# A change to a kernel

A Trainium2 kernel in raw Bass. Each change is traced through the code before it is run; then its result is given, and at the end why.

## The inputs

From the reference program:

~~~python
kernel_name = 'mk_lm_tower_d1_tok_ids256_r4_9eec68'
~~~

The reference program's inputs, by name, type and shape:

~~~text
x: int32 [32, 512]
L0_tok_emb1: float32 [128, 64]
L0_tok_emb2: float32 [128, 64]
L0_tok_W: float32 [64, 128]
L0_tok_b: float32 [64]
L0_attn_Wq: float32 [64, 256]
L0_attn_Wk: float32 [64, 256]
L0_attn_Wv: float32 [64, 256]
L0_attn_Wo: float32 [256, 64]
L0_attn_bo: float32 [64]
L0_ffn_weight: float32 [64, 64]
L0_ffn_bias: float32 [64]
~~~

## The kernel

This version passes the check below. Parts that the changes do not touch are left out, as marked.

~~~python
from contextlib import ExitStack
import concourse.bass as bass
from concourse import mybir
ALU = mybir.AluOpType
ACT = mybir.ActivationFunctionType
AX_X = mybir.AxisListType.X
F32 = mybir.dt.float32
F32R = mybir.dt.float32r
BF16 = mybir.dt.bfloat16
I32 = mybir.dt.int32
P = 128
BATCH, SEQ, C = 32, 512, 64
CODES = 128
H, D = 8, 32
HG = 4
GROUPS = H // HG
T = SEQ // P
SCALE = float(D) ** -0.5
EPS = 1e-5
SLOPES = [2.0 ** -(h + 1) for h in range(H)]
MASKED = -3.0e38
SHIFT = CODES.bit_length() - 1
QK_ROWS = 3 * D
ALIBI_ROWS = QK_ROWS + 2
ALL_ROWS = ALIBI_ROWS + 2
PAIR_BANKS = 5
UNIT_BANKS = 2 * PAIR_BANKS
STEPS = GROUPS * UNIT_BANKS
LAG = 15
STACK_DMAS = HG * 3
def bank_blocks(k):
    if k == 4:
        return [(0, 2, 0), (1, 2, 2 * P)]
    if k % 2 == 0:
        return [(k // 2, 4, 0)]
    return [(k // 2, 3, 0), (k // 2, 1, 3 * P)]
def block_place(h, extent):
    for k in range(PAIR_BANKS):
        for hh, e, col in bank_blocks(k):
            if hh == h and e == extent:
                return k, col
def build(nc, x, emb1, emb2, tok_w, tok_b, wq, wk, wv, wo, bo, ffn_w, ffn_b, out):
    codes_dram = nc.dram_tensor("codes_scratch", (2, BATCH * SEQ), BF16, kind="Internal").ap()
    out_rows = out.rearrange("b (t p) c -> b p t c", p=P)
    with ExitStack() as ctx:
        def sb(name, shape, dt=F32):
            return ctx.enter_context(nc.sbuf_tensor(name, shape, dt))
        def bank(name, dt=F32):
            return ctx.enter_context(nc.psum_tensor(name, [P, 512], dt))
        def sem(name):
            return ctx.enter_context(nc.semaphore(name))
        h_all = sb("h_all", [P, BATCH, T, C])
        stack = [sb(f"stack{i}", [P, 2, H, SEQ], F32R) for i in range(2)]
        probs = sb("probs", [P, GROUPS, 2, PAIR_BANKS, 512])
        values = [sb(f"values{i}", [P, T, H, D]) for i in range(2)]
        nat = [sb(f"nat{g}", [P, 4, SEQ], F32R) for g in range(GROUPS)]
        xs = [sb(f"xs{i}", [P, SEQ], F32R) for i in range(2)]
        x2 = sb("x2", [P, T, 2, C])
# ... lines 59 to 72 left out
        ffn_b_bc = sb("ffn_b_bc", [P, C])
        tok_b_bc = sb("tok_b_bc", [P, C])
        ident = sb("ident", [P, P])
        ident_bf = sb("ident_bf", [P, P], BF16)
        causal = sb("causal", [P, P], BF16)
        ones = sb("ones", [P, D])
        eps = sb("eps", [P, 1])
        code_id = sb("code_id", [P, 1])
        neg_max = [sb(f"neg_max{g}", [P, HG * T]) for g in range(GROUPS)]
        nm_parts = [sb(f"nm_parts{g}", [P, 2, HG * T], F32R) for g in range(GROUPS)]
        nm_rows = [sb(f"nm_rows{g}", [2 * HG * T, P], F32R) for g in range(GROUPS)]
        bn1 = sb("bn1", [P, T, 6])
        bn2 = sb("bn2", [P, T, 6])
# ... lines 86 to 93 left out
        pos = probs[:, 0, 0, 2, :]
# ... lines 95 to 99 left out
        coef = probs[:, 0, 0, 4, C:C + 4 * H].rearrange("p (a h) -> p a h", a=4)
        tok = probs[:, 0, 1, 0, 0:P].bitcast(I32)
        tok_code = probs[:, 0, 1, 1, 0:2 * P].bitcast(I32).rearrange("p (e n) -> p e n", e=2)
        tok_f = probs[:, 0, 1, 2, 0:P]
        tok_bf = probs[:, 0, 1, 3, 0:P].bitcast(BF16).rearrange("p (e n) -> p e n", e=2)
        iota_i = probs[:, 0, 1, 4, :].bitcast(I32)
        code_bc = [probs[:, 1, 0, i, :].bitcast(BF16).rearrange("p (e n) -> p e n", e=2) for i in range(2)]
        onehot = [probs[:, 1, 1, i, :].bitcast(BF16).rearrange("p (e n) -> p e n", e=2) for i in range(2)]
        m_bank = [bank(f"m_bank{i}") for i in range(2)]
        s_bank = [bank(f"s_bank{i}") for i in range(2)]
        o_bank = bank("o_bank")
        l_bank = bank("l_bank")
# ... lines 112 to 115 left out
        const = sem("const")
        vconst = sem("vconst")
        pconst = sem("pconst")
        codes_stored = sem("codes_stored")
        code_loaded = [sem(f"code_loaded{i}") for i in range(2)]
        onehot_done = sem("onehot_done")
        emb_ready = sem("emb_ready")
        h_done = sem("h_done")
        x_ready = sem("x_ready")
        xt_ready = sem("xt_ready")
# ... lines 126 to 132 left out
        v_done = sem("v_done")
        m_ready = sem("m_ready")
        m_used = sem("m_used")
        nm_high = sem("nm_high")
        nm_split = sem("nm_split")
        nmt_ready = sem("nmt_ready")
        nm_row = sem("nm_row")
        nm_loaded = [sem(f"nm_loaded{g}") for g in range(GROUPS)]
        s_ready = sem("s_ready")
        exp_done = sem("exp_done")
        masked = sem("masked")
        mix_done = sem("mix_done")
        sum_log = sem("sum_log")
        inv_ready = sem("inv_ready")
        mixed_done = sem("mixed_done")
# ... lines 148 to 166 left out
        held = {e: sem(f"held_{n}") for n, e in (("sp", mybir.EngineType.SP), ("pool", mybir.EngineType.Pool),
                                                 ("dve", mybir.EngineType.DVE))}
        class Row:
            def __init__(self, b, parity, looped):
                self.b, self.parity, self.looped = b, parity, looped
            def has(self, d):
                return self.looped or 0 <= self.b + d < BATCH
            def par(self, d):
                return (self.parity + d) % 2
        def await_count(eng, semaphore, value):
            if not isinstance(value, int) or value > 0:
                eng.wait_ge(semaphore, value)
        def hold(eng):
            eng.sem_inc(held[eng.engine], 1)
        def over_rows(eng, iteration):
            for b in range(-2, 4):
                iteration(Row(b, b % 2, False))
            with eng.Fori(2, BATCH // 2 - 1) as pair:
                iteration(Row(2 * pair, 0, True))
                iteration(Row(2 * pair + 1, 1, True))
            for b in range(BATCH - 2, BATCH + 2):
                iteration(Row(b, b % 2, False))
        def weight_bank(row, r):
            return (-1, r + STEPS - LAG) if r < LAG else (0, r - LAG)
        A_QK = {2: 0, 4: 1, 6: 2, 10: 3}
        A_V = {12: 0, 16: 1}
        MIX = {7: (-1, 0, 0), 9: (-1, 0, 1), 11: (-1, 0, 2), 13: (-1, 0, 3),
               17: (-1, 1, 0), 19: (-1, 1, 1), 1: (-2, 1, 2), 3: (-2, 1, 3)}
        MAX_ROWS = {1: (-1, 1), 11: (0, 0)}
        NORM = {4: (-2, 1), 14: (-1, 0)}
        B_JOBS = {"max1": (-1, nm_row, 2, 2), "y": (-2, res_done, 1, 1), "max0": (0, nm_row, 2, 1),
                  "ft": (-2, ft_done, 1, 1), "fo": (-2, out_ready, 1, 1)}
        def await_b_bank(eng, row, job):
            names = list(B_JOBS)
            at = names.index(job)
            for back in range(1, 2 * len(names)):
                k = at - back
                name, shift = names[k % len(names)], k // len(names)
                d, semaphore, per_row, n = B_JOBS[name]
                if row.has(d + shift):
                    await_count(eng, semaphore, per_row * (row.b + d + shift) + n)
                    return
        block = ctx.enter_context(nc.Block())
        @block.sync
        def _(sp):
            sp.dma_start(tok, x.rearrange("b (q n) -> (b q) n", n=P)).then_inc(tok_loaded, 16)
            with nc.allow_non_contiguous_dma("weights and broadcasts, once"):
                for half in (0, C):
                    for n, w in enumerate((wq, wk, wv)):
                        sp.dma_start(stage[half:half + C, n * H * D:(n + 1) * H * D], w).then_inc(loaded, 16)
                sp.dma_start(wo_sb[:], wo.rearrange("(g p) c -> p g c", p=P)).then_inc(loaded, 16)
                sp.dma_start(emb_in[:, 0:C], emb1).then_inc(loaded, 16)
                sp.dma_start(emb_in[:, C:2 * C], emb2).then_inc(loaded, 16)
                sp.dma_start(tokw_in[0:C, :], tok_w).then_inc(loaded, 16)
                sp.dma_start(ffnw_in[0:C, :], ffn_w).then_inc(loaded, 16)
                for dst, src in ((bo_bc, bo), (ffn_b_bc, ffn_b), (tok_b_bc, tok_b)):
                    sp.dma_start(dst[:], src.partition_broadcast(P)).then_inc(loaded, 16)
                sp.wait_ge(vconst, 6)
                sp.dma_start(codes_dram.rearrange("e (p n) -> p e n", n=P), tok_bf).then_inc(codes_stored, 16)
                sp.wait_ge(codes_stored, 16)
                def load_codes(b, par):
                    sp.dma_start(code_bc[par],
                                 codes_dram[:, bass.ds(b * SEQ, SEQ)].partition_broadcast(P)
                                 ).then_inc(code_loaded[par], 16)
                for par in range(2):
                    load_codes(par, par)
                with sp.Fori(1, BATCH // 2) as pair:
                    for par in range(2):
                        sp.wait_ge(onehot_done, 2 * pair + par - 1)
                        load_codes(2 * pair + par, par)
            def load_max_rows(row, d, g):
                if row.has(d):
                    n = row.b + d
                    sp.wait_ge(nm_row, 2 * n + g + 1)
                    sp.dma_start(stack[row.par(d)][ALIBI_ROWS:ALL_ROWS, 0, g * HG:(g + 1) * HG, :].bitcast(F32),
                                 nm_rows[g][:].bitcast(F32)).then_inc(nm_loaded[g], 16)
            def load_stacks(row, g):
                if row.has(1):
                    n = row.b + 1
                    await_count(sp, s_ready, STEPS * (n - 2) + UNIT_BANKS * (g + 1))
                    hold(sp)
                    sp.wait_ge(qk_split, 4 * n + 2 * g + 2)
                    for j in range(HG):
                        for s, parts in enumerate((slice(0, 3, 2), slice(1, 3), slice(1, 4, 2))):
                            sp.dma_start(stack[row.par(1)][s * D:(s + 1) * D, :, g * HG + j, :].bitcast(F32),
                                         nat[g][j * D:(j + 1) * D, parts, :].bitcast(F32)).then_inc(stacked[g], 16)
            def iteration(row):
                load_max_rows(row, -1, 1)
                load_stacks(row, 0)
                load_max_rows(row, 0, 0)
                load_stacks(row, 1)
                if row.has(-2):
                    n = row.b - 2
                    sp.wait_ge(out_ready, n + 1)
                    sp.dma_start(out_rows[n] if isinstance(n, int) else
                                 out_rows[bass.ds(n, 1)].rearrange("o p t c -> (o p) t c"),
                                 out_sb[:]).then_inc(out_stored, 16)
            over_rows(sp, iteration)
            sp.wait_ge(out_stored, 16 * BATCH)
        @block.gpsimd
        def _(pool):
            count = [0]
            def step(ins):
                count[0] += 1
                ins.then_inc(const, 1)
                pool.wait_ge(const, count[0])
            step(pool.memset(ident[:], 0.0))
            step(pool.affine_select(out=ident[:], in_=ident[:], compare_op=ALU.not_equal, fill=1.0, base=0,
                                    pattern=[[-1, P]], channel_multiplier=1))
            step(pool.tensor_copy(ident_bf[:], ident[:]))
            step(pool.memset(causal[:], 0.0))
            step(pool.affine_select(out=causal[:], in_=causal[:], compare_op=ALU.is_ge, fill=MASKED, base=0,
                                    pattern=[[-1, P]], channel_multiplier=1))
# ... lines 280 to 296 left out
                                            fill=row_value, base=-(QK_ROWS + at), pattern=[[0, H]],
                                            channel_multiplier=1))
            assert count[0] == CONST_STEPS
            def diagonals(row, d, pair):
                if row.has(d):
                    n = row.b + d
                    g, half = divmod(pair, 2)
                    pool.wait_ge(exp_done, STEPS * n + PAIR_BANKS * (pair + 1))
                    hold(pool)
                    banks = probs[:, g, half, :, :]
                    for part, width in ((banks[:, :, 0:P], 5), (banks[:, 1:4:2, 3 * P:4 * P], 2),
                                        (banks[:, 4:5, 2 * P:3 * P], 1)):
                        ins = pool.affine_select(out=part, in_=part, compare_op=ALU.is_ge, fill=0.0, base=0,
                                                 pattern=[[0, width], [1, P]], channel_multiplier=-1)
                    ins.then_inc(masked, 1)
            def iteration(row):
                if row.has(-2):
                    n = row.b - 2
                    await_count(pool, res_done, n)
                    pool.wait_ge(h_done, BATCH)
                    pool.tensor_tensor(h_bo[:], h_all[:, n, :, :] if isinstance(n, int) else
                                       h_all[:, bass.ds(n, 1), :, :].rearrange("p o t c -> p (o t) c"),
                                       bo_bc[:, :].unsqueeze(1).broadcast_to([P, T, C]),
                                       ALU.add).then_inc(h_bo_ready, 1)
                diagonals(row, -1, 1)
                diagonals(row, -1, 2)
                if row.has(-2):
                    n = row.b - 2
                    pool.wait_ge(mv2_done, n + 1)
                    pool.tensor_tensor(centred2[:], ffn_in[:, :, 1, :],
                                       mv2[:, :, 0:1].broadcast_to([P, T, C]), ALU.subtract).then_inc(cen2_done, 1)
                    pool.wait_ge(cen2_done, n + 1)
                    pool.wait_ge(rstd2_done, n + 1)
                    await_count(pool, ft_ready, n)
                    pool.tensor_tensor(ffn_in[:, :, 0, :], centred2[:],
                                       rstd2[:, :].unsqueeze(2).broadcast_to([P, T, C]),
                                       ALU.mult).then_inc(x2_ready, 1)
                diagonals(row, -1, 3)
                if row.has(2):
                    n = row.b + 2
                    pool.wait_ge(mv1_done, n + 1)
                    pool.wait_ge(h_done, BATCH)
                    pool.tensor_tensor(centred[:], h_all[:, n, :, :] if isinstance(n, int) else
                                       h_all[:, bass.ds(n, 1), :, :].rearrange("p o t c -> p (o t) c"),
                                       mv1[:, :, 0:1].broadcast_to([P, T, C]), ALU.subtract).then_inc(cen1_done, 1)
                    pool.wait_ge(cen1_done, n + 1)
                    pool.wait_ge(rstd1_done, n + 1)
                    await_count(pool, xt_ready, n)
                    for copy in range(2):
                        ins = pool.tensor_tensor(x2[:, :, copy, :], centred[:],
                                                 rstd1[:, :].unsqueeze(2).broadcast_to([P, T, C]), ALU.mult)
                    ins.then_inc(x_ready, 1)
                diagonals(row, 0, 0)
            over_rows(pool, iteration)
        @block.scalar
        def _(act):
            def tanh_rows(b, par):
                act.wait_ge(emb_ready, b + 1)
                act.wait_ge(const, CONST_STEPS)
                dst = (h_all[:, b, :, :].rearrange("p t c -> p (t c)") if isinstance(b, int) else
                       h_all[:, bass.ds(b, 1), :, :].rearrange("p o t c -> p (o t c)"))
                act.activation(dst, m_bank[par][:, 0:T * C], ACT.Tanh).then_inc(h_done, 1)
            for par in range(2):
                tanh_rows(par, par)
            with act.Fori(1, BATCH // 2) as pair:
                for par in range(2):
                    tanh_rows(2 * pair + par, par)
            act.preload_act_table_set("natural_log_exp_and_others")
            def exp_bank(row, r):
                d, idx = weight_bank(row, r)
                if not row.has(d):
                    return
                n, g = row.b + d, idx // UNIT_BANKS
                half, k = divmod(idx % UNIT_BANKS, PAIR_BANKS)
                if idx % UNIT_BANKS == 0:
                    await_count(act, mix_done, 8 * (n - 1) + 4 * g + 4)
                act.wait_ge(s_ready, STEPS * n + idx + 1)
                act.activation(probs[:, g, half, k, :], s_bank[idx % 2][:], ACT.Exp).then_inc(exp_done, 1)
            def x_high(row):
                if row.has(1):
                    n = row.b + 1
                    act.wait_ge(xt_ready, n + 1)
                    await_count(act, v_ready, 2 * (n - 2) + 2)
                    act.copy(xs[row.par(1)][:], a_bank[:]).then_inc(xh_done, 1)
            def qk_high(row, c):
                if row.has(1):
                    n, g = row.b + 1, c // 2
                    await_count(act, stacked[g], 16 * STACK_DMAS * n)
                    act.wait_ge(qk_ready, 4 * n + c + 1)
                    if c % 2 == 0:
                        ins = act.mul(nat[g][:, 1, :], a_bank[:], SCALE)
                    else:
                        ins = act.copy(nat[g][:, 2, :], a_bank[:])
                    ins.then_inc(qk_hi, 1)
            def copy_values(row, c):
                if row.has(0):
                    await_count(act, mix_done, 8 * (row.b - 2) + 8)
                    act.wait_ge(v_ready, 2 * row.b + c + 1)
                    act.copy(values[row.par(0)][:, 2 * c:2 * c + 2, :, :],
                             a_bank[:].rearrange("p (t h d) -> p t h d", t=2, h=H)).then_inc(v_done, 1)
            def copy_max_rows(row, d, g):
                if row.has(d):
                    n = row.b + d
                    await_count(act, nm_loaded[g], 16 * n)
                    act.wait_ge(nmt_ready, 2 * n + g + 1)
                    act.copy(nm_rows[g][:], b_bank[0:2 * HG * T, 0:P]).then_inc(nm_row, 1)
            def invert_sums(row, d, g):
                if row.has(d):
                    n = row.b + d
                    act.wait_ge(mix_done, 8 * n + 4 * g + 4)
                    act.activation(log_sum[:], l_bank[:], ACT.Ln).then_inc(sum_log, 1)
                    await_count(act, mixed_done, 2 * n + g)
                    act.wait_ge(sum_log, 2 * n + g + 1)
                    act.activation(inv_sum[:], log_sum[:], ACT.Exp, scale=-1.0).then_inc(inv_ready, 1)
            def rsqrt(n, which, mv, mv_done, log_done, rstd, rstd_used, rstd_done):
                act.wait_ge(mv_done, n + 1)
                act.activation(logv[:, which, :].unsqueeze(2), mv[:, :, 1:2], ACT.Ln,
                               bias=eps[:, 0:1]).then_inc(log_done, 1)
                await_count(act, rstd_used, n)
                act.wait_ge(log_done, n + 1)
                act.activation(rstd[:], logv[:, which, :], ACT.Exp, scale=-0.5).then_inc(rstd_done, 1)
            def iteration(row):
                for r in range(STEPS):
                    if r == 1:
                        x_high(row)
                    if r - 1 in A_QK:
                        qk_high(row, A_QK[r - 1])
                    if r - 1 in A_V:
                        copy_values(row, A_V[r - 1])
                    if r - 1 in MAX_ROWS:
                        copy_max_rows(row, *MAX_ROWS[r - 1])
                    if r in NORM:
                        invert_sums(row, *NORM[r])
                    if r == 10 and row.has(-2):
                        rsqrt(row.b - 2, 1, mv2, mv2_done, log2_done, rstd2, x2_ready, rstd2_done)
                    if r == 14 and row.has(2):
                        rsqrt(row.b + 2, 0, mv1, mv1_done, log1_done, rstd1, x_ready, rstd1_done)
                    if r == 15 and row.has(-2):
                        n = row.b - 2
                        await_count(act, fo_ready, n)
                        act.wait_ge(ft_ready, n + 1)
                        act.copy(ffn_in_t[:], b_bank[:]).then_inc(ft_done, 1)
                    exp_bank(row, r)
            over_rows(act, iteration)
        @block.vector
        def _(dve):
            count = [0]
            def step(ins):
                count[0] += 1
                ins.then_inc(vconst, 1)
                dve.wait_ge(vconst, count[0])
# ... lines 448 to 458 left out
            dve.tensor_copy(ffn_rhs[0:C, :], a_bank[0:C, 2 * P:2 * P + C]).then_inc(vconst, 1)
            dve.tensor_copy(ffn_rhs[C:P, :], ident[C:P, C:P]).then_inc(vconst, 1)
            count[0] += 4
            dve.wait_ge(pconst, 4)
# ... lines 463 to 467 left out
            step(dve.tensor_tensor(tab_rest[:, :, 0, :], tab_rest[:, :, 1, :], tabs[:, :, 1, :], ALU.subtract))
            step(dve.tensor_copy(tabs[:, :, 2, :], tab_rest[:, :, 0, :]))
            assert count[0] == TABLE_STEPS
            step(dve.tensor_copy(w_hi[:], stage))
            step(dve.tensor_tensor(w_lo[:], stage, w_hi[:].bitcast(F32), ALU.subtract))
            dve.wait_ge(const, CONST_STEPS)
            for i in range(2):
                for side in range(2):
                    for h in range(H):
                        ins = dve.tensor_scalar(stack[i][QK_ROWS:ALL_ROWS, side, h, :], pos[QK_ROWS:ALL_ROWS, :],
                                                coef[QK_ROWS:ALL_ROWS, 2 * side, h:h + 1],
                                                coef[QK_ROWS:ALL_ROWS, 2 * side + 1, h:h + 1], ALU.mult, ALU.add)
            step(ins)
            assert count[0] == SETUP_STEPS
            def one_hot(b, par):
                dve.wait_ge(code_loaded[par], 16 * (b // 2 + 1) if isinstance(b, int) else b * 8 - 8 * par + 16)
                if not isinstance(b, int):
                    dve.wait_ge(emb_ready, b - 1)
                dve.tensor_scalar(onehot[par], code_bc[par], code_id[:, 0:1], None,
                                  ALU.is_equal).then_inc(onehot_done, 1)
            for par in range(2):
                one_hot(par, par)
            with dve.Fori(1, BATCH // 2) as pair:
                for par in range(2):
                    one_hot(2 * pair + par, par)
            def maxima(row, r):
                if not row.has(0):
                    return
                g, idx = divmod(r, UNIT_BANKS)
                half, k = divmod(idx, PAIR_BANKS)
                src = m_bank[r % 2]
                view = neg_max[g][:, :].rearrange("p (h t) -> p h t", t=T)
                dve.wait_ge(m_ready, STEPS * row.b + r + 1)
                if k == 4:
                    ins = dve.tensor_reduce(view[:, 2 * half:2 * half + 2, 1:2],
                                            src[:].rearrange("p (h s) -> p h s", h=2), AX_X, ALU.max, negate=True)
                else:
                    for h, extent, col in bank_blocks(k):
                        ins = dve.tensor_reduce(view[:, 2 * half + h, extent - 1:extent],
                                                src[:, col:col + extent * P], AX_X, ALU.max, negate=True)
                ins.then_inc(m_used, 1)
            def split_max(row, d, g):
                if row.has(d):
                    n = row.b + d
                    await_count(dve, nmt_ready, 2 * (n - 1) + g + 1)
                    dve.wait_ge(m_used, STEPS * n + UNIT_BANKS * (g + 1))
                    dve.tensor_copy(nm_parts[g][:, 0, :], neg_max[g][:]).then_inc(nm_high, 1)
                    dve.wait_ge(nm_high, 2 * n + g + 1)
                    dve.tensor_tensor(nm_parts[g][:, 1, :], neg_max[g][:], nm_parts[g][:, 0, :].bitcast(F32),
                                      ALU.subtract).then_inc(nm_split, 1)
            def x_low(row):
                if row.has(1):
                    n = row.b + 1
                    lo = xs[row.par(1)][C:P, :]
                    dve.wait_ge(xh_done, n + 1)
                    dve.tensor_tensor(lo, a_bank[C:P, :], lo.bitcast(F32), ALU.subtract).then_inc(x_split, 1)
            def qk_low(row, c):
                if row.has(1):
# ... lines 526 to 535 left out
            def normalise(row, d, g):
                if row.has(d):
                    n = row.b + d
                    await_count(dve, y_ready, n)
                    dve.wait_ge(inv_ready, 2 * n + g + 1)
                    dve.tensor_tensor(mixed[g][:], o_bank[:], inv_sum[:], ALU.mult).then_inc(mixed_done, 1)
# ... lines 542 to 577 left out
            def add_ffn_bias(row):
                if row.has(-2):
                    n = row.b - 2
                    await_count(dve, out_stored, 16 * n)
                    dve.wait_ge(fo_ready, n + 1)
                    dve.tensor_tensor(out_sb[:], b_bank[:, 0:T * C].rearrange("p (t c) -> p t c", t=T),
                                      ffn_b_bc[:, :].unsqueeze(1).broadcast_to([P, T, C]),
                                      ALU.add).then_inc(out_ready, 1)
            def iteration(row):
                for r in range(STEPS):
                    if r == 0:
                        split_max(row, -1, 1)
                    if r == UNIT_BANKS:
                        split_max(row, 0, 0)
                    maxima(row, r)
                    if r == 1:
                        x_low(row)
                    if r - 1 in A_QK:
                        qk_low(row, A_QK[r - 1])
                    if r - 1 in NORM:
                        normalise(row, *NORM[r - 1])
                    if r == 9:
                        residual(row)
                    if r == 12:
                        statistics(row)
                    if r == 19:
                        add_ffn_bias(row)
            over_rows(dve, iteration)
        @block.tensor
        def _(pe):
            pe.wait_ge(const, CONST_STEPS)
            pe.wait_ge(loaded, 16 * LOADS)
            pe.transpose(a_bank[:, 0:P], emb_in, ident[:])
            pe.transpose(a_bank[:, P:P + C], tokw_in[0:C, :], ident[0:C, 0:C]).then_inc(pconst, 1)
            pe.transpose(a_bank[0:C, 2 * P:2 * P + C], ffnw_in[0:C, :], ident[0:C, 0:C]).then_inc(pconst, 1)
            pe.wait_ge(vconst, 8)
            pe.matmul(b_bank[:, 0:C], embT[0:C, :], tokwT[0:C, :], start=True, stop=True).then_inc(pconst, 1)
            pe.matmul(o_bank[:, 0:C], embT[C:P, :], tokwT[C:P, :], start=True, stop=True).then_inc(pconst, 1)
            pe.wait_ge(vconst, TABLE_STEPS)
            def embed(b, par):
                pe.wait_ge(onehot_done, b + 1)
                if not isinstance(b, int):
                    pe.wait_ge(h_done, b - 1)
                for t in range(T):
                    for e in range(2):
                        for part in range(3):
                            ins = pe.matmul(m_bank[par][:, t * C:(t + 1) * C],
                                            onehot[par][:, e, t * P:(t + 1) * P], tabs[:, e, part, :],
                                            start=(e == 0 and part == 0), stop=(e == 1 and part == 2))
                ins.then_inc(emb_ready, 1)
            for par in range(2):
                embed(par, par)
            with pe.Fori(1, BATCH // 2) as pair:
                for par in range(2):
                    embed(2 * pair + par, par)
            pe.wait_ge(h_done, BATCH)
            pe.wait_ge(vconst, SETUP_STEPS)
            def max_scores(row, r):
                if not row.has(0):
                    return
                g, idx = divmod(r, UNIT_BANKS)
                half, k = divmod(idx, PAIR_BANKS)
                st, dst = stack[row.par(0)], m_bank[r % 2]
                if idx == 0:
                    pe.wait_ge(stacked[g], 16 * STACK_DMAS * (row.b + 1))
                await_count(pe, m_used, STEPS * row.b + r - 1)
                for hh, extent, col in bank_blocks(k):
                    head, diag = g * HG + 2 * half + hh, (extent - 1) * P
                    pe.matmul(dst[:, col:col + extent * P], st[0:ALIBI_ROWS, 0, head, diag:diag + P],
                              st[0:ALIBI_ROWS, 1, head, 0:extent * P], start=True, stop=False)
                    ins = pe.matmul(dst[:, col + diag:col + diag + P], ident_bf[:], causal[:],
                                    start=False, stop=True)
                ins.then_inc(m_ready, 1)
            def weight_scores(row, r):
                d, index = weight_bank(row, r)
                if not row.has(d):
                    return
                n = row.b + d
                g, idx = divmod(index, UNIT_BANKS)
                half, k = divmod(idx, PAIR_BANKS)
                st, dst = stack[row.par(d)], s_bank[index % 2]
                if idx == 0:
                    pe.wait_ge(nm_loaded[g], 16 * (n + 1))
                await_count(pe, exp_done, STEPS * n + index - 1)
                for hh, extent, col in bank_blocks(k):
                    head, first = g * HG + 2 * half + hh, SEQ - extent * P
                    ins = pe.matmul(dst[:, col:col + extent * P], st[0:ALL_ROWS, 1, head, first:first + P],
                                    st[0:ALL_ROWS, 0, head, first:SEQ], start=True, stop=True)
                ins.then_inc(s_ready, 1)
            def mix(row, d, g, i):
# ... lines 668 to 670 left out
                if i == 0:
                    pe.wait_ge(masked, 4 * n + 2 * g + 2)
                    pe.wait_ge(v_done, 2 * n + 2)
                    await_count(pe, sum_log, 2 * n + g)
                    await_count(pe, mixed_done, 2 * n + g)
                for dst, weights in ((o_bank, values[row.par(d)]), (l_bank, None)):
                    for hh in range(HG):
                        k, col = block_place(hh % 2, T - i)
                        ins = pe.matmul(dst[hh * D:(hh + 1) * D, i * P:SEQ],
                                        ones[:] if weights is None else weights[:, i, g * HG + hh, :],
                                        probs[:, g, hh // 2, k, col:col + SEQ - i * P],
                                        start=(i == 0), stop=(i == T - 1))
                ins.then_inc(mix_done, 1)
            def transpose_x(row):
                if row.has(1):
                    n = row.b + 1
                    if row.has(-1):
                        pe.wait_ge(v_done, 2 * (n - 1))
                    else:
                        await_count(pe, qk_split, 4 * n)
                    pe.wait_ge(x_ready, n + 1)
                    for t in range(T):
                        ins = pe.transpose(a_bank[:, t * P:(t + 1) * P],
                                           x2[:, t, :, :].rearrange("p a c -> p (a c)"), ident[:])
                    ins.then_inc(xt_ready, 1)
# ... lines 696 to 719 left out
            def transpose_max(row, d, g):
                if row.has(d):
                    n = row.b + d
                    await_b_bank(pe, row, f"max{g}")
                    pe.wait_ge(nm_split, 2 * n + g + 1)
                    pe.transpose(b_bank[0:2 * HG * T, 0:P],
                                 nm_parts[g][:].bitcast(F32).rearrange("p a n -> p (a n)"),
                                 ident[:]).then_inc(nmt_ready, 1)
            def iteration(row):
                for r in range(STEPS):
                    max_scores(row, r)
                    weight_scores(row, r)
                    if r in MIX:
                        mix(row, *MIX[r])
                    if r == 0:
                        transpose_x(row)
                    if r in A_QK:
                        project_qk(row, A_QK[r])
                    if r in A_V:
                        project_v(row, A_V[r])
                    if r in MAX_ROWS:
                        transpose_max(row, *MAX_ROWS[r])
                    if r == 8 and row.has(-2):
                        n = row.b - 2
                        await_b_bank(pe, row, "y")
                        pe.wait_ge(mixed_done, 2 * n + 2)
                        for t in range(T):
                            for g in range(GROUPS):
                                ins = pe.matmul(b_bank[:, t * C:(t + 1) * C], mixed[g][:, t * P:(t + 1) * P],
                                                wo_sb[:, g, :], start=(g == 0), stop=(g == GROUPS - 1))
                        ins.then_inc(y_ready, 1)
                    if r == 14 and row.has(-2):
                        n = row.b - 2
                        await_b_bank(pe, row, "ft")
                        pe.wait_ge(x2_ready, n + 1)
                        for t in range(T):
                            ins = pe.transpose(b_bank[:, t * P:(t + 1) * P],
                                               ffn_in[:, t, :, :].rearrange("p a c -> p (a c)"), ident[:])
                        ins.then_inc(ft_ready, 1)
                    if r == 18 and row.has(-2):
                        n = row.b - 2
                        await_b_bank(pe, row, "fo")
                        for t in range(T):
                            ins = pe.matmul(b_bank[:, t * C:(t + 1) * C], ffn_in_t[:, t * P:(t + 1) * P],
                                            ffn_rhs[:], start=True, stop=True)
                        ins.then_inc(fo_ready, 1)
            over_rows(pe, iteration)
LOADS = 6 + 1 + 2 + 1 + 1 + 3
CONST_STEPS = 10 + 4 + 2 * H + 2
TABLE_STEPS = 6 + 4 + 7
SETUP_STEPS = TABLE_STEPS + 3
_INS = ["x", "L0_tok_emb1", "L0_tok_emb2", "L0_tok_W", "L0_tok_b", "L0_attn_Wq", "L0_attn_Wk", "L0_attn_Wv",
        "L0_attn_Wo", "L0_attn_bo", "L0_ffn_weight", "L0_ffn_bias"]
def kernel(**inputs):
# ... lines 774 to 779 left out
    for name in _INS:
        a = _np.ascontiguousarray(inputs[name])
        arrays[f"in_{name}_dram"] = a
        args.append(nc.dram_tensor(f"in_{name}_dram", a.shape, _mybir.dt.from_np(a.dtype),
                                   kind="ExternalInput").ap())
    args.append(nc.dram_tensor("out_0_dram", (BATCH, SEQ, C), _mybir.dt.float32, kind="ExternalOutput").ap())
# ... lines 786 to 789 left out
~~~

## The check

Each version is built for the chip and then run in the instruction-level simulator with its race detector on. The run must end, and the outputs must be finite and agree with the reference within bounds. A version can fail by a data race, a semaphore race, a deadlock, NaN or inf, wrong values, a read of memory that it has not written, or a refusal by the build. The simulator fills memory that was never written with NaN and refuses most reads of bytes that still belong to an earlier tile.

## Change 1, to the kernel above

~~~diff
--- before.py
+++ after.py
@@ -28,6 +28,7 @@
 STEPS = GROUPS * UNIT_BANKS
 LAG = 15
 STACK_DMAS = HG * 3
+RING = 4
 def bank_blocks(k):
     if k == 4:
         return [(0, 2, 0), (1, 2, 2 * P)]
@@ -52,6 +53,7 @@
         h_all = sb("h_all", [P, BATCH, T, C])
         stack = [sb(f"stack{i}", [P, 2, H, SEQ], F32R) for i in range(2)]
         probs = sb("probs", [P, GROUPS, 2, PAIR_BANKS, 512])
+        tail = [sb(f"tail{g}", [P, HG, 2 * P]) for g in range(GROUPS)]
         values = [sb(f"values{i}", [P, T, H, D]) for i in range(2)]
         nat = [sb(f"nat{g}", [P, 4, SEQ], F32R) for g in range(GROUPS)]
         xs = [sb(f"xs{i}", [P, SEQ], F32R) for i in range(2)]
@@ -73,13 +75,14 @@
         ffn_b_bc = sb("ffn_b_bc", [P, C])
         tok_b_bc = sb("tok_b_bc", [P, C])
         ident = sb("ident", [P, P])
-        ident_bf = sb("ident_bf", [P, P], BF16)
         causal = sb("causal", [P, P], BF16)
         ones = sb("ones", [P, D])
         eps = sb("eps", [P, 1])
         code_id = sb("code_id", [P, 1])
-        neg_max = [sb(f"neg_max{g}", [P, HG * T]) for g in range(GROUPS)]
-        nm_parts = [sb(f"nm_parts{g}", [P, 2, HG * T], F32R) for g in range(GROUPS)]
+        key_max = [sb(f"key_max{g}", [P, 2, HG, T]) for g in range(GROUPS)]
+        row_max = [sb(f"row_max{g}", [P, HG, T]) for g in range(GROUPS)]
+        unused = sb("unused", [P, 2, 2, P], BF16)
+        nm_parts = [sb(f"nm_parts{g}", [P, 2, HG, T], F32R) for g in range(GROUPS)]
         nm_rows = [sb(f"nm_rows{g}", [2 * HG * T, P], F32R) for g in range(GROUPS)]
         bn1 = sb("bn1", [P, T, 6])
         bn2 = sb("bn2", [P, T, 6])
@@ -103,7 +106,7 @@
         tok_f = probs[:, 0, 1, 2, 0:P]
         tok_bf = probs[:, 0, 1, 3, 0:P].bitcast(BF16).rearrange("p (e n) -> p e n", e=2)
         iota_i = probs[:, 0, 1, 4, :].bitcast(I32)
-        code_bc = [probs[:, 1, 0, i, :].bitcast(BF16).rearrange("p (e n) -> p e n", e=2) for i in range(2)]
+        code_bc = [probs[:, 1, 0, i, :].bitcast(BF16).rearrange("p (e n) -> p e n", e=2) for i in range(RING)]
         onehot = [probs[:, 1, 1, i, :].bitcast(BF16).rearrange("p (e n) -> p e n", e=2) for i in range(2)]
         m_bank = [bank(f"m_bank{i}") for i in range(2)]
         s_bank = [bank(f"s_bank{i}") for i in range(2)]
@@ -117,8 +120,9 @@
         vconst = sem("vconst")
         pconst = sem("pconst")
         codes_stored = sem("codes_stored")
-        code_loaded = [sem(f"code_loaded{i}") for i in range(2)]
+        code_loaded = [sem(f"code_loaded{i}") for i in range(RING)]
         onehot_done = sem("onehot_done")
+        bias_copied = sem("bias_copied")
         emb_ready = sem("emb_ready")
         h_done = sem("h_done")
         x_ready = sem("x_ready")
@@ -133,6 +137,7 @@
         v_done = sem("v_done")
         m_ready = sem("m_ready")
         m_used = sem("m_used")
+        max_done = sem("max_done")
         nm_high = sem("nm_high")
         nm_split = sem("nm_split")
         nmt_ready = sem("nmt_ready")
@@ -141,6 +146,8 @@
         s_ready = sem("s_ready")
         exp_done = sem("exp_done")
         masked = sem("masked")
+        tail_two = sem("tail_two")
+        tail_done = sem("tail_done")
         mix_done = sem("mix_done")
         sum_log = sem("sum_log")
         inv_ready = sem("inv_ready")
@@ -224,16 +231,19 @@
                 sp.wait_ge(vconst, 6)
                 sp.dma_start(codes_dram.rearrange("e (p n) -> p e n", n=P), tok_bf).then_inc(codes_stored, 16)
                 sp.wait_ge(codes_stored, 16)
-                def load_codes(b, par):
-                    sp.dma_start(code_bc[par],
+                def load_codes(b, i):
+                    sp.dma_start(code_bc[i],
                                  codes_dram[:, bass.ds(b * SEQ, SEQ)].partition_broadcast(P)
-                                 ).then_inc(code_loaded[par], 16)
-                for par in range(2):
-                    load_codes(par, par)
-                with sp.Fori(1, BATCH // 2) as pair:
-                    for par in range(2):
-                        sp.wait_ge(onehot_done, 2 * pair + par - 1)
-                        load_codes(2 * pair + par, par)
+                                 ).then_inc(code_loaded[i], 16)
+                for i in range(RING):
+                    load_codes(i, i)
+                with sp.Fori(1, BATCH // RING) as turn:
+                    for i in range(RING):
+                        sp.wait_ge(onehot_done, RING * (turn - 1) + i + 1)
+                        load_codes(RING * turn + i, i)
+                sp.wait_ge(const, BIAS_STEPS)
+                sp.dma_start(stack[1][QK_ROWS:ALL_ROWS, :, :, :].bitcast(F32),
+                             stack[0][QK_ROWS:ALL_ROWS, :, :, :].bitcast(F32)).then_inc(bias_copied, 16)
             def load_max_rows(row, d, g):
                 if row.has(d):
                     n = row.b + d
@@ -273,7 +283,6 @@
             step(pool.memset(ident[:], 0.0))
             step(pool.affine_select(out=ident[:], in_=ident[:], compare_op=ALU.not_equal, fill=1.0, base=0,
                                     pattern=[[-1, P]], channel_multiplier=1))
-            step(pool.tensor_copy(ident_bf[:], ident[:]))
             step(pool.memset(causal[:], 0.0))
             step(pool.affine_select(out=causal[:], in_=causal[:], compare_op=ALU.is_ge, fill=MASKED, base=0,
                                     pattern=[[-1, P]], channel_multiplier=1))
@@ -297,6 +306,12 @@
                                             fill=row_value, base=-(QK_ROWS + at), pattern=[[0, H]],
                                             channel_multiplier=1))
             assert count[0] == CONST_STEPS
+            for side in range(2):
+                for h in range(H):
+                    step(pool.tensor_scalar(stack[0][QK_ROWS:ALL_ROWS, side, h, :], pos[QK_ROWS:ALL_ROWS, :],
+                                            coef[QK_ROWS:ALL_ROWS, 2 * side, h:h + 1],
+                                            coef[QK_ROWS:ALL_ROWS, 2 * side + 1, h:h + 1], ALU.mult, ALU.add))
+            assert count[0] == BIAS_STEPS
             def diagonals(row, d, pair):
                 if row.has(d):
                     n = row.b + d
@@ -309,6 +324,13 @@
                         ins = pool.affine_select(out=part, in_=part, compare_op=ALU.is_ge, fill=0.0, base=0,
                                                  pattern=[[0, width], [1, P]], channel_multiplier=-1)
                     ins.then_inc(masked, 1)
+                    pool.wait_ge(masked, 4 * n + pair + 1)
+                    sums = tail[g][:, 2 * half:2 * half + 2, :]
+                    pool.tensor_tensor(sums, banks[:, 1:4:2, P:3 * P],
+                                       banks[:, 4, :].rearrange("p (h s) -> p h s", h=2), ALU.add).then_inc(tail_two, 1)
+                    pool.wait_ge(tail_two, 4 * n + pair + 1)
+                    pool.tensor_tensor(sums[:, :, P:2 * P], sums[:, :, P:2 * P], banks[:, 1:4:2, 3 * P:4 * P],
+                                       ALU.add).then_inc(tail_done, 1)
             def iteration(row):
                 if row.has(-2):
                     n = row.b - 2
@@ -356,11 +378,11 @@
                 dst = (h_all[:, b, :, :].rearrange("p t c -> p (t c)") if isinstance(b, int) else
                        h_all[:, bass.ds(b, 1), :, :].rearrange("p o t c -> p (o t c)"))
                 act.activation(dst, m_bank[par][:, 0:T * C], ACT.Tanh).then_inc(h_done, 1)
-            for par in range(2):
-                tanh_rows(par, par)
-            with act.Fori(1, BATCH // 2) as pair:
-                for par in range(2):
-                    tanh_rows(2 * pair + par, par)
+            for i in range(RING):
+                tanh_rows(i, i % 2)
+            with act.Fori(1, BATCH // RING) as turn:
+                for i in range(RING):
+                    tanh_rows(RING * turn + i, i % 2)
             act.preload_act_table_set("natural_log_exp_and_others")
             def exp_bank(row, r):
                 d, idx = weight_bank(row, r)
@@ -468,53 +490,60 @@
             step(dve.tensor_tensor(tab_rest[:, :, 0, :], tab_rest[:, :, 1, :], tabs[:, :, 1, :], ALU.subtract))
             step(dve.tensor_copy(tabs[:, :, 2, :], tab_rest[:, :, 0, :]))
             assert count[0] == TABLE_STEPS
+            dve.wait_ge(const, CONST_STEPS)
+            def one_hot(turn, i):
+                b = RING * turn + i
+                dve.wait_ge(code_loaded[i], 16 * turn + 16)
+                await_count(dve, emb_ready, b - 1)
+                dve.tensor_scalar(onehot[i % 2], code_bc[i], code_id[:, 0:1], None,
+                                  ALU.is_equal).then_inc(onehot_done, 1)
+            for i in range(RING):
+                one_hot(0, i)
+            with dve.Fori(1, BATCH // RING) as turn:
+                for i in range(RING):
+                    one_hot(turn, i)
             step(dve.tensor_copy(w_hi[:], stage))
             step(dve.tensor_tensor(w_lo[:], stage, w_hi[:].bitcast(F32), ALU.subtract))
-            dve.wait_ge(const, CONST_STEPS)
-            for i in range(2):
-                for side in range(2):
-                    for h in range(H):
-                        ins = dve.tensor_scalar(stack[i][QK_ROWS:ALL_ROWS, side, h, :], pos[QK_ROWS:ALL_ROWS, :],
-                                                coef[QK_ROWS:ALL_ROWS, 2 * side, h:h + 1],
-                                                coef[QK_ROWS:ALL_ROWS, 2 * side + 1, h:h + 1], ALU.mult, ALU.add)
+            for g in range(GROUPS):
+                ins = dve.memset(key_max[g][:, 0, :, 0:1], MASKED)
             step(ins)
             assert count[0] == SETUP_STEPS
-            def one_hot(b, par):
-                dve.wait_ge(code_loaded[par], 16 * (b // 2 + 1) if isinstance(b, int) else b * 8 - 8 * par + 16)
-                if not isinstance(b, int):
-                    dve.wait_ge(emb_ready, b - 1)
-                dve.tensor_scalar(onehot[par], code_bc[par], code_id[:, 0:1], None,
-                                  ALU.is_equal).then_inc(onehot_done, 1)
-            for par in range(2):
-                one_hot(par, par)
-            with dve.Fori(1, BATCH // 2) as pair:
-                for par in range(2):
-                    one_hot(2 * pair + par, par)
             def maxima(row, r):
                 if not row.has(0):
                     return
                 g, idx = divmod(r, UNIT_BANKS)
                 half, k = divmod(idx, PAIR_BANKS)
                 src = m_bank[r % 2]
-                view = neg_max[g][:, :].rearrange("p (h t) -> p h t", t=T)
+                full, diagonal = key_max[g][:, 0, :, :], key_max[g][:, 1, :, :]
                 dve.wait_ge(m_ready, STEPS * row.b + r + 1)
                 if k == 4:
-                    ins = dve.tensor_reduce(view[:, 2 * half:2 * half + 2, 1:2],
-                                            src[:].rearrange("p (h s) -> p h s", h=2), AX_X, ALU.max, negate=True)
+                    dve.tensor_reduce(full[:, 2 * half:2 * half + 2, 1:2],
+                                      src[:].rearrange("p (h s) -> p h s", h=2)[:, :, 0:P], AX_X, ALU.max)
                 else:
-                    for h, extent, col in bank_blocks(k):
-                        ins = dve.tensor_reduce(view[:, 2 * half + h, extent - 1:extent],
-                                                src[:, col:col + extent * P], AX_X, ALU.max, negate=True)
+                    h, extent, col = bank_blocks(k)[0]
+                    dve.tensor_reduce(full[:, 2 * half + h, extent - 1:extent],
+                                      src[:, col:col + (extent - 1) * P], AX_X, ALU.max)
+                for h, extent, col in bank_blocks(k):
+                    diag = col + (extent - 1) * P
+                    ins = dve.tensor_tensor_reduce(out=unused[:, r % 2, h, :] if k == 4 else unused[:, r % 2, int(extent == 1), :],
+                                                   in0=src[:, diag:diag + P], in1=causal[:],
+                                                   scale=1.0, scalar=MASKED, op0=ALU.add, op1=ALU.max,
+                                                   accum_out=diagonal[:, 2 * half + h, extent - 1:extent])
                 ins.then_inc(m_used, 1)
             def split_max(row, d, g):
                 if row.has(d):
                     n = row.b + d
                     await_count(dve, nmt_ready, 2 * (n - 1) + g + 1)
                     dve.wait_ge(m_used, STEPS * n + UNIT_BANKS * (g + 1))
-                    dve.tensor_copy(nm_parts[g][:, 0, :], neg_max[g][:]).then_inc(nm_high, 1)
+                    dve.tensor_tensor(row_max[g][:], key_max[g][:, 0, :, :], key_max[g][:, 1, :, :],
+                                      ALU.max).then_inc(max_done, 1)
+                    dve.wait_ge(max_done, 2 * n + g + 1)
+                    dve.tensor_scalar(nm_parts[g][:, 0, :, :], row_max[g][:], -1.0, None,
+                                      ALU.mult).then_inc(nm_high, 1)
                     dve.wait_ge(nm_high, 2 * n + g + 1)
-                    dve.tensor_tensor(nm_parts[g][:, 1, :], neg_max[g][:], nm_parts[g][:, 0, :].bitcast(F32),
-                                      ALU.subtract).then_inc(nm_split, 1)
+                    dve.scalar_tensor_tensor(out=nm_parts[g][:, 1, :, :], in0=row_max[g][:], scalar=-1.0,
+                                             in1=nm_parts[g][:, 0, :, :].bitcast(F32), op0=ALU.mult,
+                                             op1=ALU.subtract).then_inc(nm_split, 1)
             def x_low(row):
                 if row.has(1):
                     n = row.b + 1
@@ -616,8 +645,7 @@
             pe.wait_ge(vconst, TABLE_STEPS)
             def embed(b, par):
                 pe.wait_ge(onehot_done, b + 1)
-                if not isinstance(b, int):
-                    pe.wait_ge(h_done, b - 1)
+                await_count(pe, h_done, b - 1)
                 for t in range(T):
                     for e in range(2):
                         for part in range(3):
@@ -625,12 +653,14 @@
                                             onehot[par][:, e, t * P:(t + 1) * P], tabs[:, e, part, :],
                                             start=(e == 0 and part == 0), stop=(e == 1 and part == 2))
                 ins.then_inc(emb_ready, 1)
-            for par in range(2):
-                embed(par, par)
-            with pe.Fori(1, BATCH // 2) as pair:
-                for par in range(2):
-                    embed(2 * pair + par, par)
+            for i in range(RING):
+                embed(i, i % 2)
+            with pe.Fori(1, BATCH // RING) as turn:
+                for i in range(RING):
+                    embed(RING * turn + i, i % 2)
             pe.wait_ge(h_done, BATCH)
+            pe.wait_ge(const, BIAS_STEPS)
+            pe.wait_ge(bias_copied, 16)
             pe.wait_ge(vconst, SETUP_STEPS)
             def max_scores(row, r):
                 if not row.has(0):
@@ -643,10 +673,8 @@
                 await_count(pe, m_used, STEPS * row.b + r - 1)
                 for hh, extent, col in bank_blocks(k):
                     head, diag = g * HG + 2 * half + hh, (extent - 1) * P
-                    pe.matmul(dst[:, col:col + extent * P], st[0:ALIBI_ROWS, 0, head, diag:diag + P],
-                              st[0:ALIBI_ROWS, 1, head, 0:extent * P], start=True, stop=False)
-                    ins = pe.matmul(dst[:, col + diag:col + diag + P], ident_bf[:], causal[:],
-                                    start=False, stop=True)
+                    ins = pe.matmul(dst[:, col:col + extent * P], st[0:ALIBI_ROWS, 0, head, diag:diag + P],
+                                    st[0:ALIBI_ROWS, 1, head, 0:extent * P], start=True, stop=True)
                 ins.then_inc(m_ready, 1)
             def weight_scores(row, r):
                 d, index = weight_bank(row, r)
@@ -673,13 +701,25 @@
                     pe.wait_ge(v_done, 2 * n + 2)
                     await_count(pe, sum_log, 2 * n + g)
                     await_count(pe, mixed_done, 2 * n + g)
-                for dst, weights in ((o_bank, values[row.par(d)]), (l_bank, None)):
-                    for hh in range(HG):
-                        k, col = block_place(hh % 2, T - i)
-                        ins = pe.matmul(dst[hh * D:(hh + 1) * D, i * P:SEQ],
-                                        ones[:] if weights is None else weights[:, i, g * HG + hh, :],
-                                        probs[:, g, hh // 2, k, col:col + SEQ - i * P],
-                                        start=(i == 0), stop=(i == T - 1))
+                for hh in range(HG):
+                    k, col = block_place(hh % 2, T - i)
+                    ins = pe.matmul(o_bank[hh * D:(hh + 1) * D, i * P:SEQ], values[row.par(d)][:, i, g * HG + hh, :],
+                                    probs[:, g, hh // 2, k, col:col + SEQ - i * P],
+                                    start=(i == 0), stop=(i == T - 1))
+                if i == T - 1:
+                    pe.wait_ge(tail_done, 4 * n + 2 * g + 2)
+                for hh in range(HG):
+                    k, col = block_place(hh % 2, T - i)
+                    if i == 0:
+                        first, last, weights = 0, SEQ, probs[:, g, hh // 2, k, col:col + SEQ]
+                    elif i == 1:
+                        first, last, weights = P, 2 * P, probs[:, g, hh // 2, k, col:col + P]
+                    elif i == T - 1:
+                        first, last, weights = 2 * P, SEQ, tail[g][:, hh, :]
+                    else:
+                        continue
+                    ins = pe.matmul(l_bank[hh * D:(hh + 1) * D, first:last], ones[:], weights,
+                                    start=(i == 0), stop=(i == T - 1), skip_group_check=True)
                 ins.then_inc(mix_done, 1)
             def transpose_x(row):
                 if row.has(1):
@@ -723,7 +763,7 @@
                     await_b_bank(pe, row, f"max{g}")
                     pe.wait_ge(nm_split, 2 * n + g + 1)
                     pe.transpose(b_bank[0:2 * HG * T, 0:P],
-                                 nm_parts[g][:].bitcast(F32).rearrange("p a n -> p (a n)"),
+                                 nm_parts[g][:].bitcast(F32).rearrange("p a h t -> p (a h t)"),
                                  ident[:]).then_inc(nmt_ready, 1)
             def iteration(row):
                 for r in range(STEPS):
@@ -765,7 +805,8 @@
                         ins.then_inc(fo_ready, 1)
             over_rows(pe, iteration)
 LOADS = 6 + 1 + 2 + 1 + 1 + 3
-CONST_STEPS = 10 + 4 + 2 * H + 2
+CONST_STEPS = 9 + 4 + 2 * H + 2
+BIAS_STEPS = CONST_STEPS + 2 * H
 TABLE_STEPS = 6 + 4 + 7
 SETUP_STEPS = TABLE_STEPS + 3
 _INS = ["x", "L0_tok_emb1", "L0_tok_emb2", "L0_tok_W", "L0_tok_b", "L0_attn_Wq", "L0_attn_Wk", "L0_attn_Wv",
~~~

### Trace

1. Hunks in order.
- `RING = 4`; new `tail[g]` [P, 4, 256].
- `ident_bf` and `neg_max` go. `key_max`, `row_max` and bf16 `unused` arrive, and `nm_parts` becomes 4-D.
- `code_bc` and `code_loaded` grow to four slots.
- New semaphores are `bias_copied`, `max_done`, `tail_two` and `tail_done`.
- SP loads codes in a ring of four, then copies the bias rows 96:100 of stack[0] to stack[1].
- Pool drops one const step, adds 16 bias steps, and adds two adds per `diagonals`.
- ACT runs tanh by fours.
- DVE moves `one_hot` ahead of w_hi/w_lo, memsets `key_max`, and rewrites `maxima` and `split_max`.
- PE embeds by fours, adds two bias waits, drops the causal matmul, splits `mix`, and renames axes in `transpose_max`.
- Constants: CONST_STEPS base 9, BIAS_STEPS = CONST_STEPS + 16.

2. Code ring. `load_codes(4*turn+i, i)` waits `onehot_done >= 4*(turn-1)+i+1`. For turn 1, i 0 it waits 1, so row 0 has been read from slot 0. Turn 7, i 3 waits 28, which is row 27, the last user of slot 3. `code_loaded[i]` is awaited at 16, 32, ..., 128. Only one load per slot is in flight, so no partial counts mix.

3. Does `onehot[i % 2]` get overwritten early? `one_hot` for b waits `emb_ready >= b-1`, so row b-2 is embedded. `embed` waits `h_done >= b-1`, so tanh of b-2 has left that m_bank. At b=0 and 1 the count is not positive and is skipped. At b=31 both wait 30. The chain begins with PE at TABLE_STEPS, which DVE reaches before `one_hot`, so no cycle forms. Each slot of 2 x 512 bf16 is 2048 B, one 512-float probs bank. Whether lines 86 to 99 place a buffer in probs[:,1,0,2:4] is not visible.

4. Setup counts. One Pool step is removed and the base 10 becomes 9. Bias adds 2*8 = 16. DVE has w_hi, w_lo and the memset: 3 = SETUP_STEPS - TABLE_STEPS. The memset of g=0 precedes the awaited memset of g=1 on a strict FIFO queue.

5. Bias rows. Pool writes stack[0] rows 96:100 for both sides and eight heads, each step awaited. SP waits BIAS_STEPS and then copies all of it. PE waits BIAS_STEPS and `bias_copied >= 16` before any score. Could `load_max_rows` overwrite rows 98:100 during the copy? It waits `nm_row`, which needs scores from PE, hence the finished copy. `load_stacks` writes rows 0:96 only. Operands are SBUF, allowed for Pool. `pos` and `coef` are partly set in omitted Pool lines; the old DVE reader relied on CONST_STEPS, and Pool itself has now awaited it.

6. Would probs scratch be overwritten while still read? The first exp needs `s_ready`, thus PE past BIAS_STEPS and SETUP_STEPS. That covers Pool's reads of pos/coef and DVE's reads of stage.

7. `maxima`, values. Even k<4: full reduces 0:3P to column 3, and the diagonal block 3P:4P goes to column 3. Odd k: full reduces 0:2P to column 2; the diagonals are 2P:3P for column 2 and 3P:4P for column 0. k=4: full takes the first P of each half to column 1, diagonals P:2P and 3P:4P. Column 0 of full is the memset MASKED. The causal addition matches the removed ident/causal product. bf16 holds -3e38 plus a score without overflow. There is one PSUM input and one SBUF input, which the Trainium skill's PSUM page allows for VectorE.

8. Does `unused` have unordered writes? Within one r the slots differ: extent 3 uses 0, extent 1 uses 1, and k=4 uses h. The same `r % 2` slot returns at r+2. There DVE waits `m_ready >= r+3`, and PE issued that bank after `m_used >= r+1`, which is completion of the r writes. STEPS is 20, so parity carries across rows. Closed.

9. `split_max`. It waits `m_used` at 10(g+1) of row n, then `max_done` 2n+g+1, then `nm_high`. The counts follow the order g=0 row n, g=1 row n. `row_max` is next written after `nmt_ready` of n-1, which implies `nm_split` there. key_max[0] is rewritten at the next r=0, key_max[1] at r=10, both after an awaited `max_done`. The low part is -max minus hi, the old value. Flattening (a h t) keeps the 32 columns in order.

10. Score matmuls now have start and stop both True. In a bank with extents 3 and 1, the second start clears bits but not data, and nothing accumulates there. Safe.

11. Tail arithmetic. Odd banks hold key block 1 for query blocks 1..3, so P:3P is queries 2,3. Bank 4 holds key block 2 for queries 2,3. Columns 3P:4P of odd banks hold key block 3, query 3. The tail thus sums keys 1+2 for query 2 and keys 1+2+3 for query 3. `l_bank` gets key 0 everywhere at i=0, key 1 for query 1 at i=1, and the tail on 2P:SEQ at i=3. The denominators are complete. Each head is its own quadrant, so the start at i=0 clears no neighbour's bits. At i=2 `ins` is the last o_bank matmul, so `mix_done` still gains one per call.

12. Tail ordering. The Pool read follows `masked >= 4n+pair+1`, and the second add follows `tail_two`. PE at i=3 waits `tail_done >= 4n+2g+2`: for n=0, g=0 that is 2; for n=31, g=1 it is 128, the final total. Can Pool rewrite tail[g] while PE reads? Pool waits for exp of row n, and exp's first bank of g waits `mix_done >= 8(n-1)+4g+4`, the i=3 reads of n-1. Can exp overwrite probs while Pool adds? The same `mix_done` value lies behind `tail_done`. Both close.

13. Deadlock through the tail? For g=0, pair 1 is done before Pool waits on `mv2_done`; PE needs it at r=13. For g=1, i=0 at r=17 already needs `masked` of pair 3, and the tail is needed only at the next r=3. Only Pool's own adds come in between. No cycle.

14. Space grows by 8192 (tail) + 512 + 256 + 1024 - 256 - 256 = 9472 B. The omitted allocations prevent a full sum; the printed large buffers (h_all, stack, probs, values, nat, xs, x2) take 169984 B of about 212992.

15. Omitted parts of `mix`, `qk_low`, `residual`, `statistics` and others decide nothing found here. The riskiest new access is Pool's rewrite of `tail[g]` against PE's reads, closed by `await_count(act, mix_done, 8 * (n - 1) + 4 * g + 4)`. The remaining risk is the builder's view of `tensor_tensor_reduce` with a bf16 main output, and space. The forecast is a pass.

Verdict before the run: it passes the check (chance of passing: 77 in 100).

### Result

The version passed the check.

## Why change 1 passed

A near version failed with a data race:

~~~text
RaceCondition: Single-core race (core 0)
WRITE(unused) without proper synchronization with prior op WRITE(unused) which is DVE instruction #76, but this WRITE is only synchronized with DVE instructions through #74.
Prior Instruction I-2201 : DVE TENSOR_TENSOR_REDUCE_ADD_MAX out=[dt.bfloat16@unused_set:[[128, 128], [1, 128]], dt.float32@key_max0_set+19:[[32, 128], [1, 1]]] in=[dt.float32@m_bank0_set+384:[[512, 128], [1, 128]], dt.bfloat16@causal_set:[[128, 128], [1, 128]], -300000000000000000000000000000000000000, 1] isa_opcode=174 verify=True op_name=TENSOR_TENSOR_REDUCE_ADD_MAX rd1_en=True subdim=0 shape=CustomDveShape.TTSS imm2=0.0 row=1 perf_max=0 stateful=False 
[cut]
~~~

From that version to this one:

~~~diff
--- before.py
+++ after.py
@@ -82,5 +82,5 @@
         key_max = [sb(f"key_max{g}", [P, 2, HG, T]) for g in range(GROUPS)]
         row_max = [sb(f"row_max{g}", [P, HG, T]) for g in range(GROUPS)]
-        unused = sb("unused", [P, P], BF16)
+        unused = sb("unused", [P, 2, 2, P], BF16)
         nm_parts = [sb(f"nm_parts{g}", [P, 2, HG, T], F32R) for g in range(GROUPS)]
         nm_rows = [sb(f"nm_rows{g}", [2 * HG * T, P], F32R) for g in range(GROUPS)]
@@ -526,5 +526,6 @@
                 for h, extent, col in bank_blocks(k):
                     diag = col + (extent - 1) * P
-                    ins = dve.tensor_tensor_reduce(out=unused[:], in0=src[:, diag:diag + P], in1=causal[:],
+                    ins = dve.tensor_tensor_reduce(out=unused[:, r % 2, h, :] if k == 4 else unused[:, r % 2, int(extent == 1), :],
+                                                   in0=src[:, diag:diag + P], in1=causal[:],
                                                    scale=1.0, scalar=MASKED, op0=ALU.add, op1=ALU.max,
                                                    accum_out=diagonal[:, 2 * half + h, extent - 1:extent])
~~~

The place most easily broken is the discarded output of `tensor_tensor_reduce` in `maxima`. The near version's `unused` was one `[P, P]` buffer written by every diagonal reduction. Its message names a WRITE to `unused` not synchronized with the prior WRITE, DVE #76, and only synchronized through #74. The prior one reads `m_bank0_set+384` and writes `key_max0_set+19` (16 + 3), so it is the r=0, extent-4 diagonal. The later write is not named; likely it is r=1's first diagonal. At r=1 of row 0, PE awaits `m_used` of 0, so `m_ready` of 2 carries no completion of r=0.

The rule comes from the message: a DVE write over another DVE write needs an order, and queue order does not count.

Here the output is `unused[:, r % 2, h, :]` for k=4, otherwise `unused[:, r % 2, int(extent == 1), :]`. Blocks inside one r use different slots, and neighbouring r use different halves. The half returns at r+2. There DVE waits `m_ready` of 20b+r+3, and PE had passed `await_count(pe, m_used, STEPS * row.b + r - 1)`, which is 20b+r+1, the completion of the writes of r.

Nothing reads `unused`, so the near race would not change values; chip effect not run. The new `tail` reads are closed by `tail_done` and `mix_done`.

The trace in hindsight. The forecast was right. Step 8 decided it: it derives the slots that the near version lacked, and the r+2 order. Step 15 nevertheless called `tail[g]` the riskiest access; the near run points to `unused`.

Step 14 is false: "512 + 256 + 1024 - 256 - 256 = 9472 B". `key_max` adds 256, `row_max` 128, `unused` 1024 and `tail` 8192, less 256 for `ident_bf` and 128 for `neg_max`: 9216 B.

Step 3 left probs placement open, and step 6 on `stage` rested on left-out lines. The pass settles, for build and simulator only, space, the bf16 main output and that placement.

To carry over. When a reduction is fused into a VectorE instruction with a discarded main output, treat that scratch as a real write: check that every reuse of its bytes, within a step and across steps, lies behind a wait that implies the earlier write completed, or behind an explicit drain.
